# A change to a kernel

A Trainium2 kernel in raw Bass. Each change is traced through the code before it is run; then its result is given, and at the end why.

## The inputs

From the reference program:

~~~python
kernel_name = 'mk_adj_preln_d4_adj_r2_dd4dc1'
~~~

The reference program's inputs, by name, type and shape:

~~~text
x: float32 [16, 512, 256]
adj: int32 [16, 512, 512]
L0_gnn_w: float32 [256, 256]
L0_gnn_a1: float32 [256, 1]
L0_gnn_a2: float32 [256, 1]
L1_gnn_Wq: float32 [256, 256]
L1_gnn_Wk: float32 [256, 256]
L1_gnn_Wv: float32 [256, 256]
L1_gnn_Wo: float32 [256, 256]
L2_gnn_W: float32 [256, 256]
L2_gnn_a: float32 [8, 64]
L3_gnn_Wq: float32 [256, 256]
L3_gnn_Wk: float32 [256, 256]
L3_gnn_Wv: float32 [256, 256]
L3_gnn_Wg: float32 [256, 512]
L3_gnn_bg: float32 [256]
~~~

## The kernel

This version passes the check below. Parts that the changes do not touch are left out, as marked.

~~~python
from contextlib import ExitStack
import concourse.bass as bass
from concourse import mybir
F32 = mybir.dt.float32
F32R = mybir.dt.float32r
BF16 = mybir.dt.bfloat16
I32 = mybir.dt.int32
ALU = mybir.AluOpType
ACT = mybir.ActivationFunctionType
AX_X = mybir.AxisListType.X
P = 128
B, N, D = 16, 512, 256
H, DK = 8, 32
NT = N // P
DC = D // P
PAIRS = B // 2
EPS = 1e-5
MASKED = -1e30
BIG = 3.0e38
SCALE = float(DK) ** -0.5
SLOPE0, SLOPE2 = 0.1, 0.2
XW = DK + 1
VISITS = 8
LAG = 3
def layer(v):
    return (v % VISITS) // 2
def graph(v):
    return v % 2
def prepare(v):
    mask = [("mask", v)] if layer(v) == 0 else []
    norm = [("stats", v), ("norm", v), ("ht", v, 0), ("ht", v, 1)]
    if layer(v) == 0:
        return mask + norm + [("s2", v)] + [("v0", v, t) for t in range(NT)]
    if layer(v) == 2:
        return norm + [("rows", v), ("cols", v), ("vp", v, 0), ("vp", v, 1)]
    return norm + [("qk", v, 0, 0), ("qk", v, 0, 1), ("vp", v, 0), ("vp", v, 1)] \
        + ([("maskt", v, 0), ("maskt", v, 1)] if layer(v) == 1 else [])
def attend(v):
    if layer(v) == 0:
        out = [("emax", v)]
        for t in range(NT + 1):
            if t < NT:
                out.append(("e", v, t))
            if t >= 1:
                out += [("tr", v, t - 1), ("pv0", v, t - 1)]
        return out
    if layer(v) == 2:
        out = [("vx", v), ("mc", v)] + [("ms", v, t) for t in range(NT)]
        for h in range(H + 1):
            if h < H:
                out += [("bc", v, h)]
            if h >= 1:
                out += [("pc", v, h - 1)]
        return out
    out = []
    for n in range(4 * H + LAG):
        if n < 4 * H:
            out.append(("sc", v, n))
        if n >= LAG:
            done = n - LAG
            out.append(("tr", v, done))
            if done % 8 == 1 and done > 8:
                out.append(("pv", v, done // 8 - 1))
            out += {17: [("ri", v, 0)], 19: [("rb", v, 0)], 22: [("no", v, 0)]}.get(done, [])
    return out
def finish(v):
    if layer(v) in (0, 2):
        return ([("z2", v)] if layer(v) == 2 else []) + [("elu", v)]
    last = [("ri", v, 1), ("pv", v, 3), ("rb", v, 1), ("no", v, 1)]
    if layer(v) == 1:
        return last + [("y", v, 0), ("y", v, 1)]
    return last + [("cn", v, 0), ("gate", v, 0), ("cn", v, 1), ("gate", v, 1)]
def merge(main, side, start, end):
    out, done = [], 0
    for n, step in enumerate(main):
        while done < len(side) and n >= start + (end - start) * done / len(side):
            out.append(side[done])
            done += 1
        out.append(step)
    return out + side[done:]
def turn():
    out = []
    for v in range(VISITS):
        main = attend(v)
        before = finish(v - 1) if v else []
        ahead = prepare((v + 1) % VISITS)
        if layer(v) in (1, 3):
            half = next(i for i, s in enumerate(main) if s == ("sc", v, 16))
            late = [("qk", v, 1, 0), ("qk", v, 1, 1)]
            first, second = main[:half], main[half:]
            k = next((i for i, s in enumerate(ahead) if s[0] in ("vp", "qk", "s2", "rows")), 0)
            out += merge(first, late + before + ahead[:k], 1, len(first))
            out += merge(second, ahead[k:], 1, len(second) - 1)
        else:
            out += merge(main, before + ahead, 1, len(main))
    return out + finish(VISITS - 1)
PROLOGUE = prepare(0)
TURN = turn()
TIMELINE = PROLOGUE + TURN
EVENTS = {
# ... lines 101 to 103 left out
    "s2": ["s2_made", "s2_ready"], "v0": ["v_made", "v_ready"], "vp": ["v_made", "v_ready"],
    "qk": ["qk_made", "hi_ready", "lo_ready"],
    "rows": ["rows_made", "rows_ready"], "cols": ["cols_made", "cols_ready"],
    "vx": ["vx_ready"], "mc": ["mc_ready"], "ms": ["ms_made", "ms_ready"],
    "bc": ["bc_made", "edges_ready"], "pc": ["pc_made", "pc_ready", "head_ready"],
    "emax": ["shift_ready"], "e": ["scores_moved", "probs_ready"],
    "sc": ["scores_made", "scores_moved", "probs_ready"],
    "tr": ["probst_made"],
    "pv": ["out_made"], "pv0": ["out_made", "z_ready"],
    "ri": ["rinv_ready"], "rb": ["rb_made", "rb_ready"], "no": ["ot_ready"],
    "y": ["y_made", "x_ready"], "z2": ["z_ready"],
    "elu": ["elu_min", "elu_exp", "x_ready"],
    "cn": ["cn_made", "cn_used"], "gate": ["gate_made", "tanh_ready", "y_ready"],
}
def mover(step):
    return "act" if step[2] % 8 in (1, 4, 6) else "dve"
def events_of(step):
    own = EVENTS[step[0]]
    if step[0] == "tr":
        own = own + ["probst_by_" + mover(step)]
    return own
AT, PER, AHEAD = {}, {}, {}
for where, steps in (("prologue", PROLOGUE), ("turn", TURN)):
    for step in steps:
        for event in events_of(step):
# ... lines 129 to 131 left out
                AT[event, step] = PER.get(event, 0)
                PER[event] = PER.get(event, 0) + 1
CREDIT = dict(PER)
MISC = ("ht", "s2", "v0", "vp", "qk", "rows", "cols", "maskt", "ms", "rb", "y", "cn", "gate")
MISC_LAST = {"ht": "ht_ready", "s2": "s2_ready", "v0": "v_ready", "vp": "v_ready", "qk": "lo_ready",
             "rows": "rows_ready", "cols": "cols_ready", "maskt": "maskt_ready", "ms": "ms_ready",
             "rb": "rb_ready", "y": "x_ready", "cn": "cn_used", "gate": "tanh_ready"}
# ... lines 139 to 141 left out
def build(nc, x_in, adj_in, w0, w0t, a12_in, wq1, wk1, wv1, wo1, w2, w2t, a_gat, wq3, wk3, wv3, wg3, bg, out):
    with ExitStack() as ctx:
        def sb(name, shape, dt=F32):
            return ctx.enter_context(nc.sbuf_tensor(name, shape, dt))
        def ps(name, shape, dt=F32):
            return ctx.enter_context(nc.psum_tensor(name, shape, dt))
        def sem(name):
            return ctx.enter_context(nc.semaphore(name))
        x = [sb(f"x{g}", [P, NT, D]) for g in range(2)]
        mask = [sb(f"mask{g}", [P, NT, N], BF16) for g in range(2)]
        edge_t = [sb(f"edge_t{g}", [P, NT, N], BF16) for g in range(2)]
        hn = [sb(f"hn{g}", [P, NT, D]) for g in range(2)]
        ht = [sb(f"ht{g}", [P, DC, N]) for g in range(2)]
        val = [sb(f"val{g}", [P, NT, D + 1]) for g in range(2)]
        s2b = [sb(f"s2b{g}", [P, N]) for g in range(2)]
        rows = s2b
        fa = [sb(f"fa{g}", [P, NT, H]) for g in range(2)]
        fb = [sb(f"fb{g}", [P, NT, H]) for g in range(2)]
        ea = [sb(f"ea{g}", [P, NT, H]) for g in range(2)]
        eb = [sb(f"eb{g}", [P, NT, H]) for g in range(2)]
        nsj = [sb(f"nsj{g}", [P, NT, H]) for g in range(2)]
        adj = [sb(f"adj{i}", [P, N], I32) for i in range(2)]
        bn = sb("bn", [P, NT, 6])
        mv = sb("mv", [P, NT, 2])
# ... lines 166 to 173 left out
        sums = [sb(f"sums{i}", [P, 2, 4, 4]) for i in range(2)]
        rinv = sb("rinv", [P, 4, 4])
        probs_t = [sb(f"probs_t{i}", [P, 4, NT, 2 * P]) for i in range(2)]
        edges = [probs_t[0][:, 2 * i:2 * i + 2, :, :].rearrange("p a b c -> p (a b c)")
                 .rearrange("p (t n) -> p t n", t=NT) for i in range(2)]
        rb = sb("rb", [P, N])
        ot = sb("ot", [P, DC, N])
        vx = sb("vx", [P, NT, H, 2 * XW])
        msum = sb("msum", [P, NT, H, XW])
# ... lines 183 to 198 left out
        ident = sb("ident", [P, P])
        ident_b = sb("ident_b", [P, P], BF16)
        ones = sb("ones", [1, P])
        pscore = [ps(f"pscore{i}", [P, N]) for i in range(2)]
        ptrans = [ps(f"ptrans{i}", [P, N]) for i in range(2)]
        pout = [ps(f"pout{i}", [P, N]) for i in range(2)]
        pmisc = [ps(f"pmisc{i}", [P, N]) for i in range(2)]
        pmisc_b = [p[:, :].bitcast(BF16) for p in pmisc]
        S = {e: sem("s_" + e) for e in sorted({e for s in TIMELINE for e in events_of(s)})}
# ... lines 208 to 217 left out
        link_dve = sem("link_dve")
        link_act = sem("link_act")
        link_pool = sem("link_pool")
        class Walk:
            def __init__(self, eng, link=None):
                self.eng, self.link, self.linked, self.i, self.base = eng, link, 0, None, 0
            def at(self, event, step):
                here = TIMELINE_AT[self.place]
                n = AT[event, step] + 1
                if self.i is None:
                    return CREDIT[event] + n - PER[event] + AHEAD[event]
                if TURN_AT[step] > self.place - len(PROLOGUE):
                    n -= PER[event]
                return self.i * PER[event] + CREDIT[event] + AHEAD.get(event, 0) + n
            def next_link(self):
                self.linked += 1
                return (0 if self.i is None else self.i * self.per) + self.base + self.linked
            def run(self, eng_loop, do, per=0):
                self.per = per
                for self.place, step in enumerate(PROLOGUE):
                    do(step)
                self.base, self.linked = self.linked, 0
                with eng_loop(0, PAIRS) as i:
                    self.i = i
                    for n, step in enumerate(TURN):
                        self.place = len(PROLOGUE) + n
                        do(step)
                assert self.linked == per, self.linked
        TURN_AT = {s: n for n, s in enumerate(TURN)}
        TIMELINE_AT = TIMELINE
        def misc_bank(w, step):
            seq = misc_pro if w.i is None else misc_turn
            n = seq.index(step)
            return n, n % 2
        def misc_free(w, step):
            n, bank = misc_bank(w, step)
            if w.i is None:
                if n >= 2:
                    w.eng.wait_ge(S[MISC_LAST[misc_pro[n - 2][0]]], w.at(MISC_LAST[misc_pro[n - 2][0]], misc_pro[n - 2]))
            else:
                last = misc_turn[n - 2]
                w.eng.wait_ge(S[MISC_LAST[last[0]]], w.at(MISC_LAST[last[0]], last))
                if n < 2:
                    w.eng.wait_ge(S[MISC_LAST[misc_pro[-1][0]]], w.at(MISC_LAST[misc_pro[-1][0]], misc_pro[-1]))
            return bank
# ... lines 263 to 269 left out
        def unpack(n):
            return n // 16, (n // 4) % 4, n % 4
        qks = [s for s in TURN if s[0] == "qk"]
        assert len(qks) % 2 == 0
        def adj_count(w, v, t):
            if w.i is None:
                return CREDIT_ADJ + t + 1
            return w.i * 2 * NT + CREDIT_ADJ + NT + (0 if graph(v) == 1 else NT) + t + 1
        CREDIT_ADJ = 2 * NT
        def last_scores(w, step):
            _, v, b, _ = step
            here = TURN_AT[step]
            mine = [s for s in scs if s[0] == "sc" and unpack(s[2])[0] == b]
            before = [s for s in mine if TURN_AT[s] < here]
            return before[-1] if before else mine[-1]
        def last_of(w, kind, step):
            mine = [s for s in TURN if s[0] == kind]
            before = [s for s in mine if TURN_AT[s] < TURN_AT[step]]
            return before[-1] if before else mine[-1]
        def stacks(w, step):
            _, v, b, _ = step
            same = [s for s in qks if s[2:] == (b, 1)]
            turns = 0 if w.i is None else w.i
            return turns * (16 * 12 * len(same)) + 16 * 12 * (same.index(("qk", v, b, 1)) + 1) + 16
        def split_free(w, eng, step):
            n = qks.index(step)
            last = qks[n - 2]
            back = 16 * 12 * len(qks) // 4 if n < 2 else 0
            eng.wait_ge(stacked[last[2]], stacks(w, last) - back)
# ... lines 299 to 328 left out
        def _(sp):
            for name, src in (("q1", wq1), ("k1", wk1), ("v1", wv1), ("o1", wo1), ("2", w2),
                              ("q3", wq3), ("k3", wk3), ("v3", wv3)):
                sp.dma_start(w_s[name][:, :, :], src.rearrange("(c p) n -> p c n", p=P)).then_inc(w_loaded, 16)
            sp.dma_start(w0_s[:, :, 0:D], w0.rearrange("(c p) n -> p c n", p=P)).then_inc(w_loaded, 16)
            sp.dma_start(wg_s[:, :, :], wg3.rearrange("(c p) n -> p c n", p=P)).then_inc(w_loaded, 16)
            sp.dma_start(wt_s[:, 0:2, :], w0t.rearrange("(c p) n -> p c n", p=P)).then_inc(w_loaded, 16)
            sp.dma_start(wt_s[:, 2:4, :], w2t.rearrange("(c p) n -> p c n", p=P)).then_inc(w_loaded, 16)
            sp.dma_start(a12[:, :, :], a12_in.rearrange("(c p) o -> p c o", p=P)).then_inc(w_loaded, 16)
            sp.dma_start(bg_s[:, :], bg.rearrange("(a n) -> a n", a=1)).then_inc(w_loaded, 16)
            sp.wait_ge(setup_pool, 1)
            for h in range(H):
                rows_h = slice(32 * (h % 4), 32 * (h % 4) + 32)
                sp.dma_start(adiag[rows_h, h // 4, h:h + 1],
                             a_gat[h, DK:2 * DK].rearrange("(p o) -> p o", o=1)).then_inc(w_loaded, 16)
                sp.dma_start(adiag[rows_h, h // 4, 32 + h:33 + h],
                             a_gat[h, 0:DK].rearrange("(p o) -> p o", o=1)).then_inc(w_loaded, 16)
            def load_x(index, g):
                sp.dma_start(x[g][:, :, :], x_in[index, :, :].rearrange("(t p) d -> p t d", p=P))\
                    .then_inc(x_loaded[g], 16)
            def do(step):
                kind, v = step[0], step[1]
                g = graph(v)
                if kind == "mask":
                    first = w.i is None
                    index = 0 if first else ((2 * w.i + 2) % B if g == 0 else 2 * w.i + 1)
                    for t in range(NT):
                        sp.wait_ge(S["adj_used"], adj_count(w, v, t - 2))
                        sp.dma_start(adj[t % 2][:, :], adj_in[index, t * P:(t + 1) * P, :])\
                            .then_inc(adj_loaded[t % 2], 16)
                if kind == "qk":
                    _, _, b, which = step
                    if which == 0:
                        return
                    sp.wait_ge(S["hi_ready"], w.at("hi_ready", step))
                    sp.sem_inc(carried, 1)
                    sp.wait_ge(S["lo_ready"], w.at("lo_ready", step))
                    sp.sem_inc(carried, 1)
                    if not (w.i is None):
                        sp.wait_ge(S["scores_made"], w.at("scores_made", last_scores(w, step)))
                    for r, (first, apart) in enumerate(((0, 2), (0, 3), (1, 1))):
                        for head in range(4):
                            rows_h = slice(32 * head, 32 * head + 32)
                            sp.dma_start(stack[b][32 * r:32 * r + 32, :, head, :].bitcast(F32),
                                         split[rows_h, first:first + apart + 1:apart, :].bitcast(F32))\
                                .then_inc(stacked[b], 16)
                if kind == "gate" and step[2] == 1:
                    sp.wait_ge(S["y_ready"], w.at("y_ready", step))
                    where = 2 * w.i + g
                    sp.dma_start(out[where, :, :].rearrange("(t p) d -> p t d", p=P), hn[g][:, :, :])\
                        .then_inc(out_stored[g], 16)
                    load_x((2 * w.i + 2 + g) % B, g)
            load_x(0, 0)
            load_x(1, 1)
            sp.wait_ge(credits, 1)
            w = Walk(sp)
            w.run(sp.Fori, do)
            for g in range(2):
                sp.wait_ge(out_stored[g], 16 * (PAIRS + 1))
                sp.wait_ge(x_loaded[g], 16 * (PAIRS + 1))
        @block.gpsimd
        def _(pool):
            gp = nc.gpsimd
            for e in S:
                start = CREDIT_ADJ if e == "adj_used" else CREDIT[e]
                pool.sem_inc(S[e], start)
            for s in stacked + out_stored:
                pool.sem_inc(s, 16)
            pool.sem_inc(credits, 1)
            gp.memset(adiag[:, :, :], 0.0).then_inc(setup_pool, 1)
            gp.memset(ident[:, :], 0.0)
            gp.memset(ident_b[:, :], 0.0)
            gp.memset(power[:, :], -0.5)
            gp.memset(ones[:, :], 1.0).then_inc(setup_pool, 1)
            pool.wait_ge(setup_pool, 2)
            gp.affine_select(out=ident[:, :], in_=ident[:, :], compare_op=ALU.not_equal, fill=1.0,
                             base=0, pattern=[[-1, P]], channel_multiplier=1).then_inc(setup_pool, 1)
            gp.affine_select(out=ident_b[:, :], in_=ident_b[:, :], compare_op=ALU.not_equal, fill=1.0,
                             base=0, pattern=[[-1, P]], channel_multiplier=1).then_inc(setup_pool, 1)
            w = Walk(pool, link_pool)
            def do(step):
                kind, v = step[0], step[1]
                g = graph(v)
                if kind == "stats":
                    pool.wait_ge(S["stats_ready"], w.at("stats_ready", step))
                    pool.sem_inc(carried, 1)
                    gp.tensor_scalar(vare[:, :], mv[:, :, 1], EPS, None, op0=ALU.add).then_inc(link_pool, 1)
                    pool.wait_ge(link_pool, w.next_link())
                    gp.tensor_tensor(rstd[:, :], vare[:, :], power[:, :], ALU.pow)\
                        .then_inc(S["rstd_ready"], 1)
                if kind == "pc":
                    h = step[2]
                    pool.wait_ge(S["pc_ready"], w.at("pc_ready", step))
                    pool.wait_ge(S["head_ready"], w.at("head_ready", last_of(w, "pc", step)))
                    pool.wait_ge(S["ms_ready"], w.at("ms_ready", ("ms", v, NT - 1)))
                    src = part[h % 2]
                    def col(t):
                        return t[g][:, :, h:h + 1].broadcast_to([P, NT, XW])
                    gp.tensor_tensor(diff[:, :, :], msum[:, :, h, :], src[:, :, XW:2 * XW], ALU.subtract).then_inc(link_pool, 1)
                    pool.wait_ge(link_pool, w.next_link())
                    gp.tensor_tensor(diff[:, :, :], diff[:, :, :], col(eb), ALU.mult).then_inc(link_pool, 1)
                    pool.wait_ge(link_pool, w.next_link())
                    gp.tensor_tensor(numer[:, :, h, :], src[:, :, 0:XW], col(ea), ALU.mult).then_inc(link_pool, 1)
                    pool.wait_ge(link_pool, w.next_link())
                    gp.tensor_tensor(numer[:, :, h, :], numer[:, :, h, :], diff[:, :, :], ALU.add)\
                        .then_inc(S["head_ready"], 1)
            w.run(pool.Fori, do, per=sum({"stats": 1, "pc": 3}.get(s[0], 0) for s in TURN))
        @block.scalar
        def _(act):
            sc = nc.scalar
            w = Walk(act, link_act)
            act.wait_ge(credits, 1)
            def do(step):
                kind, v = step[0], step[1]
# ... lines 443 to 461 left out
                    act.wait_ge(S["qk_made"], w.at("qk_made", step))
                    split_free(w, act, step)
                    sc.activation(split[:, 2 * step[3], :], pmisc[bank][:, :], ACT.Copy).then_inc(S["hi_ready"], 1)
                if kind == "ms":
                    t = step[2]
                    act.wait_ge(S["ms_made"], w.at("ms_made", step))
                    sc.activation(msum[:, t, :, :], pmisc[bank][:, 0:H * XW]
                                  .rearrange("p (h c) -> p h c", h=H), ACT.Copy).then_inc(S["ms_ready"], 1)
                if kind == "cols":
                    act.wait_ge(S["cols_made"], w.at("cols_made", step))
# ... lines 472 to 476 left out
                    sc.activation(fa[g][:, :, :], pc[:, :, 0:8], ACT.Exp)
                    sc.activation(fb[g][:, :, :], pc[:, :, 0:8], ACT.Exp, scale=SLOPE2)
                    sc.activation(nsj[g][:, :, :], pc[:, :, 0:8], ACT.Copy, scale=-1.0)
                    sc.activation(ea[g][:, :, :], ea[g][:, :, :], ACT.Exp, scale=SLOPE2 - 1.0)
                    sc.activation(eb[g][:, :, :], eb[g][:, :, :], ACT.Exp, scale=SLOPE2 - 1.0)\
                        .then_inc(S["cols_ready"], 1)
                if kind == "pc":
# ... lines 484 to 517 left out
                if kind == "gate":
                    act.wait_ge(S["gate_made"], w.at("gate_made", step))
                    act.wait_ge(S["y_ready"], w.at("y_ready", last_of(w, "gate", step)))
                    act.wait_ge(S["x_ready"], w.at("x_ready", ("elu", 5)))
                    sc.activation(tanh, pmisc[bank][:, :].rearrange("p (t d) -> p t d", t=2),
                                  ACT.Tanh, scale=0.5).then_inc(S["tanh_ready"], 1)
            def probs_free(w, n):
                act.wait_ge(S["probst_made"], w.at("probst_made", trs[n - 4]))
            w.run(act.Fori, do, per=sum({"cols": 2}.get(s[0], 0) for s in TURN))
        LINKS = {"stats": 1, "emax": 2, "e": 1, "rows": 2, "elu": 1, "gate": 1, "z2": 2, "pv0": 1, "ri": 1}
        @block.vector
        def _(dve):
            vec = nc.vector
            w = Walk(dve, link_dve)
            dve.wait_ge(credits, 1)
            dve.wait_ge(setup_pe, 1)
            vec.tensor_copy(w0_s[:, :, D], pmisc[0][:, 0:4].rearrange("p (c a) -> p c a", c=DC)[:, :, 0])\
# ... lines 535 to 540 left out
            def do(step):
                kind, v = step[0], step[1]
                g = graph(v)
                L = layer(v)
# ... lines 545 to 562 left out
                if kind == "stats":
                    if L == 0:
                        dve.wait_ge(x_loaded[g], 16 if w.i is None else (w.i + (2 if g == 0 else 1)) * 16)
                    else:
                        dve.wait_ge(S["x_ready"], w.at("x_ready", ("y", v - 2, 1) if L == 2 else ("elu", v - 2)))
                    dve.wait_ge(S["rstd_ready"], w.at("rstd_ready", last_of(w, "stats", step))) if w.i is not None else None
                    dve.wait_ge(S["normed"], w.at("normed", last_of(w, "norm", step))) if w.i is not None else None
                    for t in range(NT):
# ... lines 571 to 678 left out
                    dve.wait_ge(link_dve, w.next_link())
                    vec.tensor_scalar(z[:, t, :], pout[t % 2][:, 0:D], small[:, 13:14], None, op0=ALU.mult)\
                        .then_inc(S["z_ready"], 1)
                if kind == "vx":
                    dve.wait_ge(S["v_ready"], w.at("v_ready", ("vp", v, 1)))
                    dve.wait_ge(S["cols_ready"], w.at("cols_ready", ("cols", v)))
                    dve.wait_ge(S["pc_made"], w.at("pc_made", ("pc", {4: 5, 5: 4}[v], H - 1)))
                    for t in range(NT):
                        src = val[g][:, t, 0:D].rearrange("p (h d) -> p h d", h=H)
                        for k, f in enumerate((fa, fb)):
                            c0 = k * XW
                            fac = f[g][:, t, :].rearrange("p (h o) -> p h o", o=1).broadcast_to([P, H, DK])
                            vec.tensor_tensor(vx[:, t, :, c0:c0 + DK], src, fac, ALU.mult)
                    for k, f in enumerate((fa, fb)):
                        ins = vec.tensor_copy(vx[:, :, :, k * XW + DK], f[g][:, :, :])
                    ins.then_inc(S["vx_ready"], 1)
                if kind == "mc":
                    dve.wait_ge(S["maskt_ready"], w.at("maskt_ready", ("maskt", 2 + g, 1)))
                    dve.wait_ge(S["pc_made"], w.at("pc_made", ("pc", {4: 5, 5: 4}[v], H - 1)))
                    dve.wait_ge(S["out_made"], w.at("out_made", ("pv", 3, 2)))
                    vec.tensor_copy(edges[0], edge_t[g][:, :, :]).then_inc(S["mc_ready"], 1)
                if kind == "bc":
                    h = step[2]
                    dst = edges[(h + 1) % 2]
                    dve.wait_ge(S["bc_made"], w.at("bc_made", step))
                    if h == 1:
                        dve.wait_ge(S["ms_made"], w.at("ms_made", ("ms", v, NT - 1)))
                    if h >= 2:
                        dve.wait_ge(S["pc_made"], w.at("pc_made", ("pc", v, h - 2)))
                    for t in range(NT):
                        ins = vec.scalar_tensor_tensor(out=dst[:, t, :], in0=pscore[h % 2][:, :],
                                                       scalar=nsj[g][:, t, h:h + 1], in1=edge_t[g][:, t, :],
                                                       op0=ALU.is_gt, op1=ALU.mult)
                    ins.then_inc(S["edges_ready"], 1)
                if kind == "z2":
                    dve.wait_ge(S["head_ready"], w.at("head_ready", ("pc", v, H - 1)))
                    den = ez[:, 0, 0:NT * H].rearrange("p (t h) -> p t h", t=NT)
                    dve.wait_ge(S["elu_exp"], w.at("elu_exp", last_of(w, "elu", ("elu", v))))
                    dve.wait_ge(S["x_ready"], w.at("x_ready", ("elu", v - 1) if v == 5 else ("elu", 1)))
                    vec.tensor_scalar(den, numer[:, :, :, DK], 1e-37, None, op0=ALU.max).then_inc(link_dve, 1)
                    dve.wait_ge(link_dve, w.next_link())
                    vec.reciprocal(den, den).then_inc(link_dve, 1)
# ... lines 721 to 726 left out
                if kind == "elu":
                    dve.wait_ge(S["z_ready"], w.at("z_ready", ("z2", v) if L == 2 else ("pv0", v, NT - 1)))
                    dve.wait_ge(S["tanh_ready"], w.at("tanh_ready", ("gate", 7, 1)))
                    vec.tensor_scalar(ez[:, :, :], z[:, :, :], 0.0, None, op0=ALU.min).then_inc(S["elu_min"], 1)
                    dve.wait_ge(S["elu_exp"], w.at("elu_exp", step))
                    vec.scalar_tensor_tensor(out=x[g][:, :, :], in0=ez[:, :, :], scalar=-1.0,
                                                     in1=x[g][:, :, :], op0=ALU.add, op1=ALU.add).then_inc(link_dve, 1)
                    dve.wait_ge(link_dve, w.next_link())
# ... lines 735 to 757 left out
        @block.tensor
        def _(pe):
            mm = nc.tensor.matmul
            w = Walk(pe)
            pe.wait_ge(w_loaded, 16 * (14 + 2 * H))
            pe.wait_ge(credits, 1)
            for c in range(DC):
# ... lines 765 to 774 left out
            def do(step):
                kind, v = step[0], step[1]
                g = graph(v)
                L = layer(v)
# ... lines 779 to 923 left out
                    last.then_inc(S["gate_made"], 1)
                if kind == "ms":
                    t = step[2]
                    pe.wait_ge(S["mc_ready"], w.at("mc_ready", ("mc", v)))
                    pe.wait_ge(S["vx_ready"], w.at("vx_ready", ("vx", v)))
                    for c in range(NT):
                        last = mm(pmisc[bank][:, 0:H * XW], edges[0][:, c, P * t:P * t + P],
                                  vx[:, c, :, XW:2 * XW], start=c == 0, stop=c == NT - 1)
                    last.then_inc(S["ms_made"], 1)
                if kind == "bc":
                    h = step[2]
                    pe.wait_ge(S["rows_ready"], w.at("rows_ready", ("rows", v)))
                    if h >= 2:
                        pe.wait_ge(S["edges_ready"], w.at("edges_ready", ("bc", v, h - 2)))
                    elif v == 5:
                        pe.wait_ge(S["edges_ready"], w.at("edges_ready", ("bc", 4, 6 + h)))
                    else:
                        pe.wait_ge(S["scores_moved"], w.at("scores_moved", ("sc", 3, 30 + h)))
                    mm(pscore[h % 2][:, :], ident[0:40, 32 + h:33 + h].broadcast_to([40, P]),
                       rows[g][0:40, :], start=True, stop=True)\
                        .then_inc(S["bc_made"], 1)
                if kind == "pc":
                    h = step[2]
                    pe.wait_ge(S["edges_ready"], w.at("edges_ready", ("bc", v, h)))
# ... lines 948 to 950 left out
                        pe.wait_ge(S["pc_ready"], w.at("pc_ready", ("pc", 4, 6 + h)))
                    else:
                        pe.wait_ge(S[moves["tr", 3, 30 + h]], w.at(moves["tr", 3, 30 + h], ("tr", 3, 30 + h)))
                    src = edges[(h + 1) % 2]
                    for t in range(NT):
                        for c in range(NT):
                            last = mm(ptrans[h % 2][:, 2 * XW * t:2 * XW * (t + 1)], src[:, c, P * t:P * t + P],
                                      vx[:, c, h, :], start=c == 0, stop=c == NT - 1)
                    last.then_inc(S["pc_made"], 1)
            w.run(pe.Fori, do)
def kernel(**inputs):
    import numpy as np
    import concourse.bacc as bacc
    from concourse.bass_utils import run_bass_kernel_spmd
    plain = lambda name: np.ascontiguousarray(inputs[name])
    turned = lambda name: np.ascontiguousarray(np.asarray(inputs[name]).T)
    arrays = {
        "x": plain("x"), "adj": plain("adj"), "w0": plain("L0_gnn_w"), "w0t": turned("L0_gnn_w"),
        "a12": np.concatenate([inputs["L0_gnn_a1"], inputs["L0_gnn_a2"]], axis=1),
        "wq1": plain("L1_gnn_Wq"), "wk1": plain("L1_gnn_Wk"), "wv1": plain("L1_gnn_Wv"), "wo1": plain("L1_gnn_Wo"),
        "w2": plain("L2_gnn_W"), "w2t": turned("L2_gnn_W"), "a_gat": plain("L2_gnn_a"),
        "wq3": turned("L3_gnn_Wq"), "wk3": turned("L3_gnn_Wk"), "wv3": turned("L3_gnn_Wv"),
        "wg3": turned("L3_gnn_Wg"), "bg": plain("L3_gnn_bg"),
    }
    nc = bacc.Bacc("TRN2", target_bir_lowering=False, num_devices=1)
    args = [nc.dram_tensor("in_" + n, a.shape, mybir.dt.from_np(a.dtype), kind="ExternalInput").ap()
            for n, a in arrays.items()]
    result = nc.dram_tensor("result", (B, N, D), F32, kind="ExternalOutput").ap()
    build(nc, *args, result)
    got = run_bass_kernel_spmd(nc, [{"in_" + n: a for n, a in arrays.items()}], core_ids=[0])
    return got.results[0]["result"]
~~~

## The check

Each version is built for the chip and then run in the instruction-level simulator with its race detector on. The run must end, and the outputs must be finite and agree with the reference within bounds. A version can fail by a data race, a semaphore race, a deadlock, NaN or inf, wrong values, a read of memory that it has not written, or a refusal by the build. The simulator fills memory that was never written with NaN and refuses most reads of bytes that still belong to an earlier tile. The race detector takes semaphore waits and drains, with what follows from them, as order. Queue order serves between TensorE's matmuls and transposes, except in the row-tile case below; on another engine it does not order a compute instruction's write after an earlier compute instruction's read, whatever the distance. It also counts as data races, when nothing orders them, two engines on one PSUM bank and 32-partition quadrant, reads included; two matmuls from different row tiles of one tiling mode into one bank and quadrant; and two Pool instructions in which different Q7 cores both read or both write the same 16 partitions, the cores being counted from each operand's start partition. A wait on an engine's compute instruction covers its earlier compute instructions. Most reads of SBUF or PSUM bytes last written under another tensor's name are refused, padding included.

## Change 1, to the kernel above

~~~diff
--- before.py
+++ after.py
@@ -32,7 +32,7 @@
     if layer(v) == 0:
         return mask + norm + [("s2", v)] + [("v0", v, t) for t in range(NT)]
     if layer(v) == 2:
-        return norm + [("rows", v), ("cols", v), ("vp", v, 0), ("vp", v, 1)]
+        return norm + [("rows", v), ("vp", v, 0), ("vp", v, 1), ("cols", v), ("xp", v)]
     return norm + [("qk", v, 0, 0), ("qk", v, 0, 1), ("vp", v, 0), ("vp", v, 1)] \
         + ([("maskt", v, 0), ("maskt", v, 1)] if layer(v) == 1 else [])
 def attend(v):
@@ -45,12 +45,13 @@
                 out += [("tr", v, t - 1), ("pv0", v, t - 1)]
         return out
     if layer(v) == 2:
-        out = [("vx", v), ("mc", v)] + [("ms", v, t) for t in range(NT)]
-        for h in range(H + 1):
-            if h < H:
-                out += [("bc", v, h)]
-            if h >= 1:
-                out += [("pc", v, h - 1)]
+        out = [("xa", v, 0), ("bc", v, 0), ("xa", v, 1), ("xb", v, 0), ("xa", v, 2), ("xb", v, 1),
+               ("bc", v, 1), ("xa", v, 3), ("xb", v, 2), ("xb", v, 3)]
+        out += [("bc", v, 2), ("ms", v, 0), ("ms", v, 1), ("bc", v, 3), ("ms", v, 2), ("ms", v, 3)]
+        for h in range(H):
+            out.append(("pc", v, h))
+            if h + 4 < H:
+                out.append(("bc", v, h + 4))
         return out
     out = []
     for n in range(4 * H + LAG):
@@ -65,7 +66,7 @@
     return out
 def finish(v):
     if layer(v) in (0, 2):
-        return ([("z2", v)] if layer(v) == 2 else []) + [("elu", v)]
+        return ([("z2", v)] if layer(v) == 2 else []) + [("elu", v), ("elu2", v)]
     last = [("ri", v, 1), ("pv", v, 3), ("rb", v, 1), ("no", v, 1)]
     if layer(v) == 1:
         return last + [("y", v, 0), ("y", v, 1)]
@@ -92,7 +93,8 @@
             out += merge(first, late + before + ahead[:k], 1, len(first))
             out += merge(second, ahead[k:], 1, len(second) - 1)
         else:
-            out += merge(main, before + ahead, 1, len(main))
+            first = 2 if v == 4 else 0
+            out += before[:first] + merge(main, before[first:] + ahead, 1, len(main))
     return out + finish(VISITS - 1)
 PROLOGUE = prepare(0)
 TURN = turn()
@@ -104,7 +106,8 @@
     "s2": ["s2_made", "s2_ready"], "v0": ["v_made", "v_ready"], "vp": ["v_made", "v_ready"],
     "qk": ["qk_made", "hi_ready", "lo_ready"],
     "rows": ["rows_made", "rows_ready"], "cols": ["cols_made", "cols_ready"],
-    "vx": ["vx_ready"], "mc": ["mc_ready"], "ms": ["ms_made", "ms_ready"],
+    "xp": ["xp_ready"], "xa": ["xhi_ready", "xrest_ready"],
+    "xb": ["xmid_ready", "xlo_ready"], "ms": ["ms_made", "ms_ready"],
     "bc": ["bc_made", "edges_ready"], "pc": ["pc_made", "pc_ready", "head_ready"],
     "emax": ["shift_ready"], "e": ["scores_moved", "probs_ready"],
     "sc": ["scores_made", "scores_moved", "probs_ready"],
@@ -112,7 +115,7 @@
     "pv": ["out_made"], "pv0": ["out_made", "z_ready"],
     "ri": ["rinv_ready"], "rb": ["rb_made", "rb_ready"], "no": ["ot_ready"],
     "y": ["y_made", "x_ready"], "z2": ["z_ready"],
-    "elu": ["elu_min", "elu_exp", "x_ready"],
+    "elu": ["elu_min", "elu_exp"], "elu2": ["x_ready"],
     "cn": ["cn_made", "cn_used"], "gate": ["gate_made", "tanh_ready", "y_ready"],
 }
 def mover(step):
@@ -132,6 +135,18 @@
                 AT[event, step] = PER.get(event, 0)
                 PER[event] = PER.get(event, 0) + 1
 CREDIT = dict(PER)
+PREPARING = ("mask", "stats", "norm", "ht", "s2", "v0", "rows", "cols", "xp", "vp", "qk", "maskt")
+FINISHING = ("ri", "rb", "no", "z2", "elu", "elu2", "y", "cn", "gate")
+DELAY = {"dve": {"tr": 1}}
+def order(engine, steps):
+    def key(n):
+        kind, v = steps[n][:2]
+        at = n + DELAY.get(engine, {}).get(kind, 0)
+        if kind in PREPARING:
+            starts = [m for m, s in enumerate(steps) if m > n and s[:2] == attend(v)[0][:2]]
+            at = min([at] + [m - 0.5 for m in starts[:1]])
+        return at
+    return sorted(range(len(steps)), key=key)
 MISC = ("ht", "s2", "v0", "vp", "qk", "rows", "cols", "maskt", "ms", "rb", "y", "cn", "gate")
 MISC_LAST = {"ht": "ht_ready", "s2": "s2_ready", "v0": "v_ready", "vp": "v_ready", "qk": "lo_ready",
              "rows": "rows_ready", "cols": "cols_ready", "maskt": "maskt_ready", "ms": "ms_ready",
@@ -159,6 +174,7 @@
         fb = [sb(f"fb{g}", [P, NT, H]) for g in range(2)]
         ea = [sb(f"ea{g}", [P, NT, H]) for g in range(2)]
         eb = [sb(f"eb{g}", [P, NT, H]) for g in range(2)]
+        sip = [sb(f"sip{g}", [P, NT, H]) for g in range(2)]
         nsj = [sb(f"nsj{g}", [P, NT, H]) for g in range(2)]
         adj = [sb(f"adj{i}", [P, N], I32) for i in range(2)]
         bn = sb("bn", [P, NT, 6])
@@ -174,8 +190,11 @@
         sums = [sb(f"sums{i}", [P, 2, 4, 4]) for i in range(2)]
         rinv = sb("rinv", [P, 4, 4])
         probs_t = [sb(f"probs_t{i}", [P, 4, NT, 2 * P]) for i in range(2)]
-        edges = [probs_t[0][:, 2 * i:2 * i + 2, :, :].rearrange("p a b c -> p (a b c)")
-                 .rearrange("p (t n) -> p t n", t=NT) for i in range(2)]
+        edges = [probs_t[0][:, i, :, :].rearrange("p b c -> p (b c)").bitcast(BF16)
+                 .rearrange("p (t n) -> p t n", t=NT) for i in range(4)]
+        parts = probs_t[1][:, :, :, :].rearrange("p a b c -> p (a b c)").bitcast(BF16)
+        part3 = [parts[:, k * NT * H * 2 * XW:(k + 1) * NT * H * 2 * XW]
+                 .rearrange("p (t h c) -> p t h c", t=NT, h=H) for k in range(3)]
         rb = sb("rb", [P, N])
         ot = sb("ot", [P, DC, N])
         vx = sb("vx", [P, NT, H, 2 * XW])
@@ -219,10 +238,10 @@
         link_act = sem("link_act")
         link_pool = sem("link_pool")
         class Walk:
-            def __init__(self, eng, link=None):
+            def __init__(self, eng, engine, link=None):
+                self.engine = engine
                 self.eng, self.link, self.linked, self.i, self.base = eng, link, 0, None, 0
             def at(self, event, step):
-                here = TIMELINE_AT[self.place]
                 n = AT[event, step] + 1
                 if self.i is None:
                     return CREDIT[event] + n - PER[event] + AHEAD[event]
@@ -234,17 +253,16 @@
                 return (0 if self.i is None else self.i * self.per) + self.base + self.linked
             def run(self, eng_loop, do, per=0):
                 self.per = per
-                for self.place, step in enumerate(PROLOGUE):
-                    do(step)
+                for self.place in order(self.engine, PROLOGUE):
+                    do(PROLOGUE[self.place])
                 self.base, self.linked = self.linked, 0
                 with eng_loop(0, PAIRS) as i:
                     self.i = i
-                    for n, step in enumerate(TURN):
+                    for n in order(self.engine, TURN):
                         self.place = len(PROLOGUE) + n
-                        do(step)
+                        do(TURN[n])
                 assert self.linked == per, self.linked
         TURN_AT = {s: n for n, s in enumerate(TURN)}
-        TIMELINE_AT = TIMELINE
         def misc_bank(w, step):
             seq = misc_pro if w.i is None else misc_turn
             n = seq.index(step)
@@ -381,7 +399,7 @@
             load_x(0, 0)
             load_x(1, 1)
             sp.wait_ge(credits, 1)
-            w = Walk(sp)
+            w = Walk(sp, "sp")
             w.run(sp.Fori, do)
             for g in range(2):
                 sp.wait_ge(out_stored[g], 16 * (PAIRS + 1))
@@ -405,7 +423,7 @@
                              base=0, pattern=[[-1, P]], channel_multiplier=1).then_inc(setup_pool, 1)
             gp.affine_select(out=ident_b[:, :], in_=ident_b[:, :], compare_op=ALU.not_equal, fill=1.0,
                              base=0, pattern=[[-1, P]], channel_multiplier=1).then_inc(setup_pool, 1)
-            w = Walk(pool, link_pool)
+            w = Walk(pool, "pool", link_pool)
             def do(step):
                 kind, v = step[0], step[1]
                 g = graph(v)
@@ -416,6 +434,24 @@
                     pool.wait_ge(link_pool, w.next_link())
                     gp.tensor_tensor(rstd[:, :], vare[:, :], power[:, :], ALU.pow)\
                         .then_inc(S["rstd_ready"], 1)
+                if kind == "xp":
+                    pool.wait_ge(S["v_ready"], w.at("v_ready", ("vp", v, 1)))
+                    pool.wait_ge(S["cols_ready"], w.at("cols_ready", ("cols", v)))
+                    pool.wait_ge(S["xlo_ready"], w.at("xlo_ready", ("xb", 9 - v, NT - 1)))
+                    for t in range(NT):
+                        src = val[g][:, t, 0:D].rearrange("p (h d) -> p h d", h=H)
+                        for k, f in enumerate((fa, fb)):
+                            c0 = k * XW
+                            fac = f[g][:, t, :].rearrange("p (h o) -> p h o", o=1).broadcast_to([P, H, DK])
+                            gp.tensor_tensor(vx[:, t, :, c0:c0 + DK], src, fac, ALU.mult)
+                    for k, f in enumerate((fa, fb)):
+                        ins = gp.tensor_copy(vx[:, :, :, k * XW + DK], f[g][:, :, :])
+                    ins.then_inc(S["xp_ready"], 1)
+                if kind == "xb":
+                    t = step[2]
+                    pool.wait_ge(S["xmid_ready"], w.at("xmid_ready", step))
+                    gp.tensor_tensor(part3[2][:, t, :, :], vx[:, t, :, :], part3[1][:, t, :, :], ALU.subtract)\
+                        .then_inc(S["xlo_ready"], 1)
                 if kind == "pc":
                     h = step[2]
                     pool.wait_ge(S["pc_ready"], w.at("pc_ready", step))
@@ -436,7 +472,7 @@
         @block.scalar
         def _(act):
             sc = nc.scalar
-            w = Walk(act, link_act)
+            w = Walk(act, "act", link_act)
             act.wait_ge(credits, 1)
             def do(step):
                 kind, v = step[0], step[1]
@@ -462,9 +498,20 @@
                     act.wait_ge(S["qk_made"], w.at("qk_made", step))
                     split_free(w, act, step)
                     sc.activation(split[:, 2 * step[3], :], pmisc[bank][:, :], ACT.Copy).then_inc(S["hi_ready"], 1)
+                if kind == "xa":
+                    t = step[2]
+                    act.wait_ge(S["xp_ready"], w.at("xp_ready", ("xp", v)))
+                    event, last_step = ("out_made", ("pv", 3, 3)) if v == 4 else ("pc_made", ("pc", 4, H - 1))
+                    act.wait_ge(S[event], w.at(event, last_step))
+                    sc.activation(part3[0][:, t, :, :], vx[:, t, :, :], ACT.Copy).then_inc(S["xhi_ready"], 1)
+                if kind == "xb":
+                    t = step[2]
+                    act.wait_ge(S["xrest_ready"], w.at("xrest_ready", ("xa", v, t)))
+                    sc.activation(part3[1][:, t, :, :], vx[:, t, :, :], ACT.Copy).then_inc(S["xmid_ready"], 1)
                 if kind == "ms":
                     t = step[2]
                     act.wait_ge(S["ms_made"], w.at("ms_made", step))
+                    act.wait_ge(S["head_ready"], w.at("head_ready", ("pc", {4: 5, 5: 4}[v], H - 1)))
                     sc.activation(msum[:, t, :, :], pmisc[bank][:, 0:H * XW]
                                   .rearrange("p (h c) -> p h c", h=H), ACT.Copy).then_inc(S["ms_ready"], 1)
                 if kind == "cols":
@@ -477,6 +524,7 @@
                     sc.activation(fa[g][:, :, :], pc[:, :, 0:8], ACT.Exp)
                     sc.activation(fb[g][:, :, :], pc[:, :, 0:8], ACT.Exp, scale=SLOPE2)
                     sc.activation(nsj[g][:, :, :], pc[:, :, 0:8], ACT.Copy, scale=-1.0)
+                    sc.activation(sip[g][:, :, :], pc[:, :, 32:40], ACT.Copy)
                     sc.activation(ea[g][:, :, :], ea[g][:, :, :], ACT.Exp, scale=SLOPE2 - 1.0)
                     sc.activation(eb[g][:, :, :], eb[g][:, :, :], ACT.Exp, scale=SLOPE2 - 1.0)\
                         .then_inc(S["cols_ready"], 1)
@@ -518,17 +566,17 @@
                 if kind == "gate":
                     act.wait_ge(S["gate_made"], w.at("gate_made", step))
                     act.wait_ge(S["y_ready"], w.at("y_ready", last_of(w, "gate", step)))
-                    act.wait_ge(S["x_ready"], w.at("x_ready", ("elu", 5)))
+                    act.wait_ge(S["x_ready"], w.at("x_ready", ("elu2", 5)))
                     sc.activation(tanh, pmisc[bank][:, :].rearrange("p (t d) -> p t d", t=2),
                                   ACT.Tanh, scale=0.5).then_inc(S["tanh_ready"], 1)
             def probs_free(w, n):
                 act.wait_ge(S["probst_made"], w.at("probst_made", trs[n - 4]))
             w.run(act.Fori, do, per=sum({"cols": 2}.get(s[0], 0) for s in TURN))
-        LINKS = {"stats": 1, "emax": 2, "e": 1, "rows": 2, "elu": 1, "gate": 1, "z2": 2, "pv0": 1, "ri": 1}
+        LINKS = {"stats": 1, "emax": 2, "e": 1, "rows": 2, "elu2": 1, "gate": 1, "z2": 2, "pv0": 1, "ri": 1}
         @block.vector
         def _(dve):
             vec = nc.vector
-            w = Walk(dve, link_dve)
+            w = Walk(dve, "dve", link_dve)
             dve.wait_ge(credits, 1)
             dve.wait_ge(setup_pe, 1)
             vec.tensor_copy(w0_s[:, :, D], pmisc[0][:, 0:4].rearrange("p (c a) -> p c a", c=DC)[:, :, 0])\
@@ -564,7 +612,7 @@
                     if L == 0:
                         dve.wait_ge(x_loaded[g], 16 if w.i is None else (w.i + (2 if g == 0 else 1)) * 16)
                     else:
-                        dve.wait_ge(S["x_ready"], w.at("x_ready", ("y", v - 2, 1) if L == 2 else ("elu", v - 2)))
+                        dve.wait_ge(S["x_ready"], w.at("x_ready", ("y", v - 2, 1) if L == 2 else ("elu2", v - 2)))
                     dve.wait_ge(S["rstd_ready"], w.at("rstd_ready", last_of(w, "stats", step))) if w.i is not None else None
                     dve.wait_ge(S["normed"], w.at("normed", last_of(w, "norm", step))) if w.i is not None else None
                     for t in range(NT):
@@ -679,32 +727,23 @@
                     dve.wait_ge(link_dve, w.next_link())
                     vec.tensor_scalar(z[:, t, :], pout[t % 2][:, 0:D], small[:, 13:14], None, op0=ALU.mult)\
                         .then_inc(S["z_ready"], 1)
-                if kind == "vx":
-                    dve.wait_ge(S["v_ready"], w.at("v_ready", ("vp", v, 1)))
-                    dve.wait_ge(S["cols_ready"], w.at("cols_ready", ("cols", v)))
-                    dve.wait_ge(S["pc_made"], w.at("pc_made", ("pc", {4: 5, 5: 4}[v], H - 1)))
-                    for t in range(NT):
-                        src = val[g][:, t, 0:D].rearrange("p (h d) -> p h d", h=H)
-                        for k, f in enumerate((fa, fb)):
-                            c0 = k * XW
-                            fac = f[g][:, t, :].rearrange("p (h o) -> p h o", o=1).broadcast_to([P, H, DK])
-                            vec.tensor_tensor(vx[:, t, :, c0:c0 + DK], src, fac, ALU.mult)
-                    for k, f in enumerate((fa, fb)):
-                        ins = vec.tensor_copy(vx[:, :, :, k * XW + DK], f[g][:, :, :])
-                    ins.then_inc(S["vx_ready"], 1)
-                if kind == "mc":
-                    dve.wait_ge(S["maskt_ready"], w.at("maskt_ready", ("maskt", 2 + g, 1)))
-                    dve.wait_ge(S["pc_made"], w.at("pc_made", ("pc", {4: 5, 5: 4}[v], H - 1)))
-                    dve.wait_ge(S["out_made"], w.at("out_made", ("pv", 3, 2)))
-                    vec.tensor_copy(edges[0], edge_t[g][:, :, :]).then_inc(S["mc_ready"], 1)
+                if kind == "xa":
+                    t = step[2]
+                    dve.wait_ge(S["xhi_ready"], w.at("xhi_ready", step))
+                    vec.tensor_tensor(vx[:, t, :, :], vx[:, t, :, :], part3[0][:, t, :, :], ALU.subtract)\
+                        .then_inc(S["xrest_ready"], 1)
                 if kind == "bc":
                     h = step[2]
-                    dst = edges[(h + 1) % 2]
+                    dst = edges[h % 4]
                     dve.wait_ge(S["bc_made"], w.at("bc_made", step))
-                    if h == 1:
-                        dve.wait_ge(S["ms_made"], w.at("ms_made", ("ms", v, NT - 1)))
-                    if h >= 2:
-                        dve.wait_ge(S["pc_made"], w.at("pc_made", ("pc", v, h - 2)))
+                    if h == 0:
+                        dve.wait_ge(S["maskt_ready"], w.at("maskt_ready", ("maskt", 2 + g, 1)))
+                    if h >= 4:
+                        dve.wait_ge(S["pc_made"], w.at("pc_made", ("pc", v, h - 4)))
+                    elif v == 5:
+                        dve.wait_ge(S["pc_made"], w.at("pc_made", ("pc", 4, h + 4)))
+                    else:
+                        dve.wait_ge(S["out_made"], w.at("out_made", ("pv", 3, 2)))
                     for t in range(NT):
                         ins = vec.scalar_tensor_tensor(out=dst[:, t, :], in0=pscore[h % 2][:, :],
                                                        scalar=nsj[g][:, t, h:h + 1], in1=edge_t[g][:, t, :],
@@ -714,7 +753,7 @@
                     dve.wait_ge(S["head_ready"], w.at("head_ready", ("pc", v, H - 1)))
                     den = ez[:, 0, 0:NT * H].rearrange("p (t h) -> p t h", t=NT)
                     dve.wait_ge(S["elu_exp"], w.at("elu_exp", last_of(w, "elu", ("elu", v))))
-                    dve.wait_ge(S["x_ready"], w.at("x_ready", ("elu", v - 1) if v == 5 else ("elu", 1)))
+                    dve.wait_ge(S["x_ready"], w.at("x_ready", ("elu2", v - 1) if v == 5 else ("elu2", 1)))
                     vec.tensor_scalar(den, numer[:, :, :, DK], 1e-37, None, op0=ALU.max).then_inc(link_dve, 1)
                     dve.wait_ge(link_dve, w.next_link())
                     vec.reciprocal(den, den).then_inc(link_dve, 1)
@@ -728,7 +767,8 @@
                     dve.wait_ge(S["z_ready"], w.at("z_ready", ("z2", v) if L == 2 else ("pv0", v, NT - 1)))
                     dve.wait_ge(S["tanh_ready"], w.at("tanh_ready", ("gate", 7, 1)))
                     vec.tensor_scalar(ez[:, :, :], z[:, :, :], 0.0, None, op0=ALU.min).then_inc(S["elu_min"], 1)
-                    dve.wait_ge(S["elu_exp"], w.at("elu_exp", step))
+                if kind == "elu2":
+                    dve.wait_ge(S["elu_exp"], w.at("elu_exp", ("elu", v)))
                     vec.scalar_tensor_tensor(out=x[g][:, :, :], in0=ez[:, :, :], scalar=-1.0,
                                                      in1=x[g][:, :, :], op0=ALU.add, op1=ALU.add).then_inc(link_dve, 1)
                     dve.wait_ge(link_dve, w.next_link())
@@ -758,7 +798,7 @@
         @block.tensor
         def _(pe):
             mm = nc.tensor.matmul
-            w = Walk(pe)
+            w = Walk(pe, "pe")
             pe.wait_ge(w_loaded, 16 * (14 + 2 * H))
             pe.wait_ge(credits, 1)
             for c in range(DC):
@@ -924,24 +964,26 @@
                     last.then_inc(S["gate_made"], 1)
                 if kind == "ms":
                     t = step[2]
-                    pe.wait_ge(S["mc_ready"], w.at("mc_ready", ("mc", v)))
-                    pe.wait_ge(S["vx_ready"], w.at("vx_ready", ("vx", v)))
-                    for c in range(NT):
-                        last = mm(pmisc[bank][:, 0:H * XW], edges[0][:, c, P * t:P * t + P],
-                                  vx[:, c, :, XW:2 * XW], start=c == 0, stop=c == NT - 1)
+                    pe.wait_ge(S["maskt_ready"], w.at("maskt_ready", ("maskt", 2 + g, 1)))
+                    pe.wait_ge(S["xlo_ready"], w.at("xlo_ready", ("xb", v, NT - 1)))
+                    for n in range(3 * NT):
+                        c, k = divmod(n, 3)
+                        last = mm(pmisc[bank][:, 0:H * XW], edge_t[g][:, c, P * t:P * t + P],
+                                  part3[k][:, c, :, XW:2 * XW], start=n == 0, stop=n == 3 * NT - 1)
                     last.then_inc(S["ms_made"], 1)
                 if kind == "bc":
                     h = step[2]
-                    pe.wait_ge(S["rows_ready"], w.at("rows_ready", ("rows", v)))
+                    pe.wait_ge(S["cols_ready"], w.at("cols_ready", ("cols", v)))
                     if h >= 2:
                         pe.wait_ge(S["edges_ready"], w.at("edges_ready", ("bc", v, h - 2)))
                     elif v == 5:
                         pe.wait_ge(S["edges_ready"], w.at("edges_ready", ("bc", 4, 6 + h)))
                     else:
                         pe.wait_ge(S["scores_moved"], w.at("scores_moved", ("sc", 3, 30 + h)))
-                    mm(pscore[h % 2][:, :], ident[0:40, 32 + h:33 + h].broadcast_to([40, P]),
-                       rows[g][0:40, :], start=True, stop=True)\
-                        .then_inc(S["bc_made"], 1)
+                    for t in range(NT):
+                        last = nc.tensor.transpose(pscore[h % 2][:, P * t:P * t + P],
+                                                   sip[g][:, t, h:h + 1].broadcast_to([P, P]), ident[:, :])
+                    last.then_inc(S["bc_made"], 1)
                 if kind == "pc":
                     h = step[2]
                     pe.wait_ge(S["edges_ready"], w.at("edges_ready", ("bc", v, h)))
@@ -951,11 +993,13 @@
                         pe.wait_ge(S["pc_ready"], w.at("pc_ready", ("pc", 4, 6 + h)))
                     else:
                         pe.wait_ge(S[moves["tr", 3, 30 + h]], w.at(moves["tr", 3, 30 + h], ("tr", 3, 30 + h)))
-                    src = edges[(h + 1) % 2]
-                    for t in range(NT):
-                        for c in range(NT):
-                            last = mm(ptrans[h % 2][:, 2 * XW * t:2 * XW * (t + 1)], src[:, c, P * t:P * t + P],
-                                      vx[:, c, h, :], start=c == 0, stop=c == NT - 1)
+                    pe.wait_ge(S["xlo_ready"], w.at("xlo_ready", ("xb", v, NT - 1)))
+                    for t in range(NT):
+                        for n in range(3 * NT):
+                            c, k = divmod(n, 3)
+                            last = mm(ptrans[h % 2][:, 2 * XW * t:2 * XW * (t + 1)],
+                                      edges[h % 4][:, c, P * t:P * t + P], part3[k][:, c, h, :],
+                                      start=n == 0, stop=n == 3 * NT - 1)
                     last.then_inc(S["pc_made"], 1)
             w.run(pe.Fori, do)
 def kernel(**inputs):
~~~

### Trace

**Step 1, the hunks in order.**
- `prepare`: layer 2 becomes norm, rows, vp0, vp1, cols, xp.
- `attend`: `vx`/`mc` become `xa`/`xb`; bc runs up to four heads ahead of pc.
- `finish`: elu splits into elu, elu2.
- `turn`: at v=4, the first two of `finish(3)` precede main.
- `EVENTS`: xp_ready, xhi/xrest, xmid/xlo are added; `x_ready` moves to elu2.
- `order`, `DELAY`, `Walk`: steps are sorted per engine.
- Buffers: `sip` is new; `edges` is four bf16 views of probs_t[0]; `part3` is three bf16 views of probs_t[1].
- Pool: xp and xb. Scalar: xa, xb, an ms wait, the sip copy. Vector: xa, new bc waits, elu2. Tensor: ms and pc in bf16, bc by transpose.

**Step 2, does `order` move anything?** A `tr` at n on dve gets key n+1, and the step at n+1 also has n+1 (n+2 if it is a tr). `sorted` is stable, so n stays first. A preparing step takes `min(n, m - 0.5)` with m > n, which is n. The result is the identity for every engine. All engines walk one TURN, and `at` subtracts PER for a step later than the current place, so no wait names a future step of the same turn. Within a step the chains are one way: xa is Scalar then Vector, xb is Scalar then Pool. No cycle appears. In the first turn, a wait on a later step asks at most CREDIT, which Pool puts there at the start.

**Step 3, shapes and bytes.** probs_t[0][:, i] holds 4·256 = 1024 fp32, or 2048 bf16, equal to NT·N. Four such views fill the tensor. `parts` has 8192 bf16; each part is 4·8·66 = 2112, three are 6336, which fits. `sip` adds 256 bytes per partition. Matmul pairs are bf16 with bf16 in both ms and pc. The ms output stays 8·33 = 264 columns, and pc uses 4·66 = 264, both below 512.

**Step 4, who writes vx and part3 before they are read?** xp writes columns 0..31 and 33..64 from val, and 32 and 65 by the two copies, so all 66 are written. Its inputs wait on `v_ready` of vp1 and on `cols_ready`. xa on Scalar waits `xp_ready` and writes part3[0]; Vector waits `xhi_ready` and subtracts in place. xb on Scalar waits `xrest_ready` and writes part3[1]; Pool waits `xmid_ready` and writes part3[2]. PE waits `xlo_ready` of xb(v,3). Every link is a semaphore. hi, mid and lo carry about 24 bits, so values hold up.

**Step 5, can xp(5) overwrite vx while v=4 still uses it?** It matters where xp(5) falls, since `at` would reach back a turn if xb(4,3) came later. At v=4 main has 10+6+12 = 28 steps. The side has 4 (rb, no, y, y) plus 9, or 13. xp is item 12: n ≥ 1 + 27·12/13 = 25.9, so it precedes main[26]. xb(4,3) is main[9], hence earlier, and `w.at("xlo_ready", ("xb", 9 - v, NT - 1))` is the current turn's value. That wait covers Pool's own reads, and through xmid and xrest the reads on Scalar and Vector. For v=4 it names xb(5,3) of the previous turn, rightly.

**Step 6, does part3 overwrite probs_t[1] too early?** At v=4, Scalar waits `out_made` of pv(3,3), and `before[:2]` places ri(3,1), pv(3,3) ahead of xa(4,0), so it is this turn's count. At v=5 the wait is pc_made(4,7), after all ms(4) and pc(4) in PE order. Vector and Pool only act after Scalar. On return, v=6 movers write probs_t; move_probs_t is only partly visible, but a mover consuming a PE transpose follows PE's pc(5,7), whose own waits cover the other readers.

**Step 7, the four edge buffers.** At v=4, h=0..3 wait pv(3,2), the same guard the removed `mc` used for probs_t[0]. h=4..7 wait pc_made(v,h-4). At v=5, h=0..3 wait pc_made(4,h+4), the last reader of `edges[h]`. The pc matmul waits edges_ready(h). pscore alternates by h%2, and PE waits edges_ready(h-2), or (4,6+h), or scores_moved(3,30+h). The bank is guarded throughout.

**Step 8, is the transpose the same broadcast?** out = in.T @ identity with in[n,m] = sip[n,t,h], so out[m,n] = sip[n]: node values along columns, repeated on all partitions. The old form selected row 32+h of rows; sip copies `pc[:, :, 32:40]`, the same adiag columns. fp32 goes into fp32. Four transposes fill 512 columns; the Trainium skill's PSUM page says packed transposes in one bank are fine as nothing accumulates. The sip read waits `cols_ready`, and nsj on Vector follows through `bc_made`. The next write of sip follows `cols_made` from PE, after the bc reads.

**Step 9, which waits left with `vx` and `mc`?** Vector's maskt wait moves to bc h==0 and PE's to ms. msum's write against Pool's reads is now held by `head_ready` of pc(5,7) or pc(4,7) in Scalar's ms. val's next writer for that graph comes after xa on either Scalar or Vector, and both have by then waited for xp_ready, directly or through xhi_ready. The rows wait is gone with its reader; the bank reuse still waits `rows_ready`.

**Step 10, what lands between elu and elu2?** ez and z must survive. At v=1 main has 13 steps and the side 12: elu goes before n=1, elu2 at n ≥ 2, before e1, while pv0(1,0), which writes z, is main[4]. stats(2), item 2, lands at n=3 and waits `x_ready` of elu2(0), ordering that write after the read. At v=5: z2 at n=1, elu at 4, elu2 at 6; only xa2 and xb1 lie between and touch neither. z2(5) waits elu2(4) and z2(4) waits elu2(1). elu(0) of the next turn follows stats(7), which waits elu2(5). The link count moves to elu2 with its `next_link`.

**Step 11, does moving cols after vp expose ht?** ht(6) for the same graph is produced by PE transposes after cols(4), and its mover waits for them, so the write follows the read.

**Step 12, operands.** Pool touches no PSUM: vx, val, fa, fb and parts are SBUF. All start at partition 0, so Q7 cores keep their own partitions. Vector's subtract takes fp32 and bf16 from SBUF; bc has one PSUM tensor input.

**Step 13, weighing.** No fault was found. The riskiest new access is xp(5) rewriting vx while v=4 is being split, closed by the `xlo_ready` wait of step 5. What remains is in hidden lines, such as an unseen reference to `("elu", ...)` for x_ready, and the transpose of a stride-0 operand. The forecast is a pass.

Verdict before the run: it passes the check (chance of passing: 80 in 100).

### Result

The version passed the check.

## Why change 1 passed

A near version read memory that it had not written, or went out of bounds:

~~~text
RuntimeError: Attempt to read data for sbuf tensor msum (id: 59) accessed memory that's partially uninitialized
~~~

From that version to this one:

~~~diff
--- before.py
+++ after.py
@@ -48,10 +48,9 @@
         out = [("xa", v, 0), ("bc", v, 0), ("xa", v, 1), ("xb", v, 0), ("xa", v, 2), ("xb", v, 1),
                ("bc", v, 1), ("xa", v, 3), ("xb", v, 2), ("xb", v, 3)]
-        for h in range(2, H + 2):
-            if h < H:
-                out.append(("bc", v, h))
-            if h < 2 + NT:
-                out.append(("ms", v, h - 2))
-            out.append(("pc", v, h - 2))
+        out += [("bc", v, 2), ("ms", v, 0), ("ms", v, 1), ("bc", v, 3), ("ms", v, 2), ("ms", v, 3)]
+        for h in range(H):
+            out.append(("pc", v, h))
+            if h + 4 < H:
+                out.append(("bc", v, h + 4))
         return out
     out = []
~~~

The place most easily broken is the order of `ms` and `pc` in `attend`. On Pool every `pc` reads all four node tiles, `msum[:, :, h, :]`, guarded by `pool.wait_ge(S["ms_ready"], w.at("ms_ready", ("ms", v, NT - 1)))`. `at` takes PER off when the named step lies later in TURN (`n -= PER[event]`), so such a wait asks for the previous turn's count. The rule comes from the code: the wait protects a read of this turn's data only if the named step does not stand later in TURN.

Here `("ms", v, 2), ("ms", v, 3)` precede the first `pc`, so the wait covers this turn. The original listed all `ms` before any `pc`, which protected it there.

The near version listed `("ms", v, h - 2)` just before `("pc", v, h - 2)`. pc 0, 1 and 2 then preceded ms 3. In the first turn pc(4,0) asked ms_ready for 8 + 4 - 8 = 4, below the starting credit of 8, so the wait passed at once. Pool could then read msum with later tiles unwritten, which matches "msum ... partially uninitialized". The message names no reader; pc(4,0) is likely. Later turns, where stale sums would be read, were not run.

On a chip. No chip run of this version is shown, and a pass in the simulator leaves that open.

The trace in hindsight. The forecast was right, but the deciding place was not examined. Step 2 states the mechanism, that `at` subtracts PER for a later step, without applying it to Pool's `ms_ready` wait in `pc`; step 9 looks only at the opposite hazard on msum, the overwrite held by `head_ready`. Step 2's "at most CREDIT" leaves out the `AHEAD` count that `at` also adds. Steps 6, 8 and 9 lean on left-out lines: the movers, the `cols` transposes and the next writer of val. The pass settles step 13's two doubts for the simulator: a hidden reference to the old `elu` event, and the transpose of a stride-0 operand.

To carry over. When a change reorders the steps of a software-pipelined list whose wait counts come from list position, check each consumer's wait against the new order: a producer moved behind its consumer turns the wait into one on the previous turn, which the starting credits satisfy.
